# A change to a kernel

A Trainium2 kernel in Tile for eight cores. Each change is traced through the code before it is run; then its result is given, and at the end why.

## The inputs

From the reference program:

~~~python
kernel_name = 'mk_seq_preln_d1_jaxref_r4_edf942'
_drawn_inputs = setup_float32
def setup_float32(seed: int=0):
    np.random.seed(seed)
    _w = jnp.asarray
    def _L0_attn_setup():
        import jax, jax.numpy as jnp
        import numpy as np
        import math
        B, S, D = (8, 512, 256)
        def _trunc_normal(key, shape, fan_in, fan_out):
            std = math.sqrt(2.0 / (fan_in + fan_out))
            return jax.random.truncated_normal(key, -3.0, 3.0, shape, jnp.float32) * std
        key = jax.random.key(0)
        kx, kq, kk, kv, ko = jax.random.split(key, 5)
        return {'in_features': jax.random.normal(kx, (B, S, D), jnp.float32), 'Wq': _trunc_normal(kq, (D, D), D, D), 'Wk': _trunc_normal(kk, (D, D), D, D), 'Wv': _trunc_normal(kv, (D, D), D, D), 'Wo': _trunc_normal(ko, (D, D), D, D)}
    _L0_attn_in = _L0_attn_setup()
    def _L0_ffn_setup():
        import jax, jax.numpy as jnp
        import numpy as np
        E = 8
        D = 256
        H = 512
        TOP_K = 2
        key = jax.random.key(0)
        k_x, k_g, k_w1, k_w2 = jax.random.split(key, 4)
        B, S = (4, 512)
        inp = {'input': jax.random.normal(k_x, (B, S, D), dtype=jnp.float32), 'Wg': jax.random.normal(k_g, (D, E), dtype=jnp.float32) * 0.02, 'W1': jax.random.normal(k_w1, (E, D, H), dtype=jnp.float32) * 0.02, 'b1': jnp.zeros((E, H), dtype=jnp.float32), 'W2': jax.random.normal(k_w2, (E, H, D), dtype=jnp.float32) * 0.02, 'b2': jnp.zeros((E, D), dtype=jnp.float32)}
        return inp
    _L0_ffn_in = _L0_ffn_setup()
    _d = {'L0_attn_in_features': _L0_attn_in['in_features'], 'L0_attn_Wq': _L0_attn_in['Wq'], 'L0_attn_Wk': _L0_attn_in['Wk'], 'L0_attn_Wv': _L0_attn_in['Wv'], 'L0_attn_Wo': _L0_attn_in['Wo'], 'L0_ffn_Wg': _L0_ffn_in['Wg'], 'L0_ffn_W1': _L0_ffn_in['W1'], 'L0_ffn_b1': _L0_ffn_in['b1'], 'L0_ffn_W2': _L0_ffn_in['W2'], 'L0_ffn_b2': _L0_ffn_in['b2']}
    _x0 = _d['L0_attn_in_features']
    _d['L0_attn_in_features'] = jax.random.normal(jax.random.fold_in(jax.random.key(0), 1), (1, 4096, 256), dtype=_x0.dtype)
    del _x0
    return _d
def setup_float32(seed=0):
    import zlib
    import numpy as np
    out = dict(_drawn_inputs(seed))
    spreads = {'L0_ffn_b1': (0.0, 0.365), 'L0_ffn_b2': (0.0, 0.1)}
    factors = {}
    for name, (base, spread) in spreads.items():
        noise = np.random.default_rng([zlib.crc32(name.encode()), seed]).standard_normal(out[name].shape)
        drawn = base * np.exp(spread * noise) if base else spread * noise
        out[name] = jnp.asarray(drawn.astype(out[name].dtype))
    for name, factor in factors.items():
        out[name] = (out[name] * factor).astype(out[name].dtype)
    return out
def setup_inputs():
    return {k: jnp.asarray(v).astype(jnp.bfloat16) for k, v in setup_float32(0).items()}
~~~

## The kernel

This version passes the check below.

~~~python
import contextlib
import ml_dtypes
import numpy as np
import concourse.bass as bass
import concourse.tile as tile
from concourse import bass_isa, mybir
from concourse.replica_groups import get_cc_xor_peer_info
BF = mybir.dt.bfloat16
F32 = mybir.dt.float32
I32 = mybir.dt.int32
U32 = mybir.dt.uint32
ACT = mybir.ActivationFunctionType
ALU = mybir.AluOpType
AX = mybir.AxisListType
EPS = 1e-5
SCALE = 1.0 / 16.0
CAP = 56
BOUND = 70.0
def input_shard_spec():
    return {}
def kernel(tc, ins, outs):
    nc = tc.nc
    x = ins["L0_attn_in_features"][0]
    out = outs[0][0]
    pid = nc.sync.partition_id()
    p = np.arange(128)[:, None]
    mask_np = np.stack([(8 * (p % 16) + p // 16 <= 8 * np.arange(16)[None, :] + c) for c in range(8)])
    mask_tab = nc.inline_tensor(mask_np.astype(ml_dtypes.bfloat16), name="mask_tab")
    cb_np = np.concatenate(
        [
            np.eye(128),
            (p < np.arange(128)[None, :]).astype(np.float64),
            np.broadcast_to(np.arange(1, CAP + 1)[None, :], (128, CAP)),
            np.broadcast_to(np.arange(8)[None, :], (128, 8)),
        ],
        axis=1,
    )
    cb_tab = nc.inline_tensor(cb_np.astype(ml_dtypes.bfloat16), name="cb_tab")
    st = contextlib.ExitStack()
    with st:
        const = st.enter_context(tc.sbuf_pool(name="const", bufs=1))
        work = st.enter_context(tc.sbuf_pool(name="work", bufs=3))
        ptp = st.enter_context(tc.sbuf_pool(name="ptp", bufs=4))
        ps_s = st.enter_context(tc.psum_pool(name="ps_s", bufs=3))
        ps_o = st.enter_context(tc.psum_pool(name="ps_o", bufs=1))
        ps_t = st.enter_context(tc.psum_pool(name="ps_t", bufs=3))
        xq = const.tile([128, 4, 256], BF, name="xq")
        xqv = x.rearrange("(j p c) d -> p j c d", p=128, c=8)
        for js in (slice(0, 1), slice(1, 4)):
            nc.sync.dma_start(out=xq[:, js].unsqueeze(2), in_=xqv[:, js, bass.ds(pid, 1), :])
        EN = mybir.EngineType
        order = tc.manual_schedule(engines={EN.PE, EN.Pool, EN.SP})
        order.__enter__()
        start = tc.manual_schedule(engines={EN.PE, EN.Pool, EN.DVE, EN.Activation})
        start.__enter__()
        epst = const.tile([128, 1], F32, name="epst")
        nc.vector.memset(epst[:], EPS)
        nc.scalar.preload_act_table_set("natural_log_exp_and_others")
        cb = const.tile([128, 128 + 128 + CAP + 8], BF, name="cb")
        wts = {n: const.tile([128, 2, 256], BF, name=n) for n in ("Wq", "Wk", "Wv", "Wo")}
        def load_w(eng, n):
            eng.dma_start(out=wts[n][:], in_=ins["L0_attn_" + n].rearrange("(t p) d -> p t d", p=128))
        load_w(nc.scalar, "Wq")
        load_w(nc.scalar, "Wk")
        nc.scalar.dma_start(out=cb[:], in_=cb_tab[:, :])
        mask = const.tile([128, 16], BF, name="mask")
        nc.sync.dma_start(out=mask[:], in_=mask_tab[bass.ds(pid, 1), :, :].rearrange("o p i -> (o p) i"))
        ident = cb[:, 0:128]
        upper = cb[:, 128:256]
        iota_c = cb[:, 256:256 + CAP]
        iota8 = cb[:, 256 + CAP:264 + CAP]
        wg = const.tile([128, 2, 8], BF, name="wg")
        nc.sync.dma_start(out=wg[:], in_=ins["L0_ffn_Wg"].rearrange("(t p) e -> p t e", p=128))
        b1r = const.tile([32, 128], BF, name="b1r")
        nc.sync.dma_start(out=b1r[:], in_=ins["L0_ffn_b1"].rearrange("e (t p) -> (e t) p", p=128))
        b2 = const.tile([8, 256], BF, name="b2")
        load_w(nc.sync, "Wv")
        load_w(nc.sync, "Wo")
        nc.sync.dma_start(out=b2[:], in_=ins["L0_ffn_b2"][:, :])
        w1 = const.tile([128, 8, 2, 512], BF, name="w1")
        w2 = const.tile([128, 8, 4, 256], BF, name="w2")
        w1v = ins["L0_ffn_W1"].rearrange("e (t p) h -> p e t h", p=128)
        w2v = ins["L0_ffn_W2"].rearrange("e (t p) d -> p e t d", p=128)
        xnq = [const.tile([128, 256], BF, name="xnq%d" % j) for j in range(4)]
        parts = [(0, 0, 4), (0, 4, 4), (1, 0, 8), (2, 0, 8), (3, 0, 8)]
        xnqT = [const.tile([128, 16, 2, w], BF, name="xnqT%d_%d" % (j, a)) for j, a, w in parts]
        vn = [const.tile([128, w, 256], BF, name="vn%d_%d" % (j, a)) for j, a, w in parts]
        xnT = [const.tile([128, 8, 32 * w], BF, name="xnT%d_%d" % (j, a)) for j, a, w in parts]
        def key_tile(g):
            n = g // 4 if g < 8 else 1 + g // 8
            return n, g - 8 * parts[n][0] - parts[n][1], parts[n][2]
        dense = {}
        def lay_dense(eng, g0, g1):
            n, a, w = key_tile(g0)
            xk = const.tile([128, 2, g1 - g0, 128], BF, name="xk%d" % g0)
            for k in range(2):
                src = xnT[n][:].rearrange("p r (b k a) -> p k a r b", k=2, a=w)[:, k, a:a + g1 - g0]
                eng.tensor_copy(xk[:, k].rearrange("p a (r b) -> p a r b", b=16), src)
            dense.update((g, xk[:, :, g - g0]) for g in range(g0, g1))
        def key_T(g, k):
            if g in dense:
                return dense[g][:, k]
            n, a, w = key_tile(g)
            return xnT[n][:].rearrange("p r (b f) -> p (r b) f", f=2 * w)[:, :, w * k + a]
        def key_rows(g, d):
            n, a, w = key_tile(g)
            return vn[n][:, a, 128 * d:128 * d + 128]
        qT = [const.tile([128, 2, 256], BF, name="qT%d" % h) for h in range(2)]
        res = [const.tile([128, 256], BF, name="res%d" % j) for j in range(4)]
        late = const.tile([128, 4, 8, 256], BF, name="late")
        flags = const.tile([1, 8, 8], F32, name="flags")
        every = [const.tile([128, 8, 256], BF, name="every%d" % j) for j in range(4)]
        cc = st.enter_context(tc.collective(replica_groups=[list(range(8))], shared_outs=[v[:] for v in vn + xnT + every + [late, flags]], sems=17))
        def rsqrt(y, v, n):
            ve = work.tile([128, n], F32, name="nv%d" % n)
            nc.scalar.activation(ve[:], v, ACT.Ln, bias=epst[:])
            nc.scalar.activation(y, ve[:], ACT.Exp, scale=-0.5)
        def ln(dst, src, js):
            n = len(js)
            stats = work.tile([128, n, 6], F32, name="stats%d" % n)
            mv = work.tile([128, n, 2], F32, name="mv%d" % n)
            rstd = work.tile([128, n], F32, name="rstd%d" % n)
            for i, j in enumerate(js):
                nc.vector.bn_stats(out=stats[:, i, :], in_=src(j))
                nc.vector.bn_aggr(out=mv[:, i, :], in_=stats[:, i, :])
            rsqrt(rstd[:], mv[:, :, 1], n)
            for i, j in enumerate(js):
                nc.vector.tensor_scalar(out=dst(j), in0=src(j), scalar1=mv[:, i, 0:1], scalar2=rstd[:, i:i + 1], op0=ALU.subtract, op1=ALU.mult)
        warm = const.tile([128, 512], BF, name="warm")
        nc.vector.memset(warm[:], 0.0)
        pw = ps_s.tile([128, 512], F32, name="pw", tag="s")
        def warm_up(n):
            for _ in range(n):
                nc.tensor.matmul(pw[:], lhsT=warm[:, 0:128], rhs=warm[:], start=True, stop=True)
        warm_up(6)
        stats = const.tile([128, 4, 6], F32, name="statsq")
        mv = const.tile([128, 4, 2], F32, name="mvq")
        std = const.tile([128, 4], F32, name="stdq")
        rstd = const.tile([128, 4], F32, name="rstdq")
        M = const.tile([128, 2, 256], BF, name="M")
        def stat(j):
            nc.vector.bn_stats(out=stats[:, j, :], in_=xq[:, j, :])
        def aggr(j):
            nc.vector.bn_aggr(out=mv[:, j, :], in_=stats[:, j, :])
        def root(js):
            nc.scalar.activation(std[:, js], mv[:, js, 1], ACT.Ln, bias=epst[:])
            nc.scalar.activation(rstd[:, js], std[:, js], ACT.Exp, scale=-0.5)
        def norm(j):
            nc.vector.tensor_scalar(out=xnq[j][:], in0=xq[:, j, :], scalar1=mv[:, j, 0:1], scalar2=rstd[:, j:j + 1], op0=ALU.subtract, op1=ALU.mult)
        def turn(j, warm=0, between=lambda: None):
            pt = ps_t.tile([128, 2, 128], BF, name="ptq", tag="t")
            for a in range(2):
                nc.tensor.transpose(pt[:, a, :], xnq[j][:, 128 * a:128 * a + 128], ident)
            warm_up(warm)
            for n, (jn, a, w) in enumerate(parts):
                if jn == j:
                    if a:
                        between()
                    nc.vector.tensor_copy(xnqT[n][:].rearrange("p b k a -> p k a b"), pt[:, :, 16 * a:16 * (a + w)].rearrange("p k (a b) -> p k a b", b=16))
                    if a == 0:
                        nc.vector.memset(xnq[j][:, 255:256], 1.0)
                    inc = cc.remote_dma_broadcast_einops(xnT[n][:], xnqT[n][:].rearrange("p b k a -> p (b k a)"), remote_sem=cc.sems[n], repeat="R p f -> S p R f")
                    own = {0: 5, 1: 6, 2: 16}
                    if n in own:
                        cc.wait_inc(cc.sems[n], inc, acquire=[xnT[n][:]])
                    vsem = cc.sems[own.get(n, n)]
                    inc2 = cc.remote_dma_broadcast_einops(
                        vn[n][:], xnq[j][16 * a:16 * (a + w), :], remote_sem=vsem, repeat="R (a b) d -> S (R b) a d", sizes=dict(a=w, b=16)
                    )
                    if n in own:
                        cc.wait_inc(vsem, inc2, acquire=[vn[n][:]])
                    else:
                        cc.wait_inc(vsem, inc + inc2, acquire=[xnT[n][:], vn[n][:]])
        def query(j):
            pt = ps_t.tile([128, 2, 128], F32, name="ptq2", tag="t")
            for n, (jn, a0, w) in enumerate(parts):
                if jn == j:
                    for a in range(2):
                        for k in range(2):
                            nc.tensor.matmul(pt[:, a, 16 * a0:16 * (a0 + w)], lhsT=M[:, k, 128 * a:128 * a + 128], rhs=xnqT[n][:, :, k, :].rearrange("p b a -> p a b"), start=(k == 0), stop=(k == 1))
            nc.scalar.copy(qT[j // 2][:, :, 128 * (j % 2):128 * (j % 2) + 128], pt[:])
        pm_ = ps_t.tile([128, 2, 256], F32, name="pm_", tag="t")
        for a in range(2):
            for k in range(2):
                nc.tensor.matmul(pm_[:, a, :], lhsT=wts["Wq"][:, k, 128 * a:128 * a + 128], rhs=wts["Wk"][:, k, :], start=(k == 0), stop=(k == 1))
        warm_up(2)
        stat(0)
        aggr(0)
        root(slice(0, 1))
        stat(1)
        aggr(1)
        nc.scalar.copy(M[:], pm_[:])
        root(slice(1, 2))
        norm(0)
        stat(2)
        aggr(2)
        root(slice(2, 3))
        turn(0, warm=1, between=lambda: norm(1))
        turn(1)
        query(0)
        query(1)
        norm(2)
        stat(3)
        turn(2)
        aggr(3)
        warm_up(1)
        wvl = const.tile([128, 2, 1], F32, name="wvl")
        wvd = const.tile([128, 2, 256], BF, name="wvd")
        Wov = const.tile([128, 2, 257], BF, name="Wov")
        WoT = const.tile([128, 2, 256], BF, name="WoT")
        b1t = const.tile([128, 32], F32, name="b1t")
        nb1 = const.tile([128, 32], F32, name="nb1")
        def make_wvd():
            nc.vector.tensor_copy(wvl[:], wts["Wv"][:, :, 255:256])
            for k in range(2):
                nc.vector.tensor_scalar(out=wvd[:, k, :], in0=wts["Wv"][:, k, :], scalar1=wvl[:, k, :], scalar2=None, op0=ALU.subtract)
        def make_wov0():
            ptw = ps_t.tile([128, 2, 256], BF, name="ptw", tag="t")
            for a in range(2):
                for b in range(2):
                    nc.tensor.transpose(ptw[:, a, 128 * b:128 * b + 128], wts["Wo"][:, b, 128 * a:128 * a + 128], ident)
            nc.vector.tensor_copy(WoT[:], ptw[:])
        def make_wov1():
            pt = ps_t.tile([128, 2, 256], F32, name="ptv", tag="t")
            for a in range(2):
                for k in range(2):
                    nc.tensor.matmul(pt[:, a, :], lhsT=wvd[:, k, 128 * a:128 * a + 128], rhs=WoT[:, k, :], start=(k == 0), stop=(k == 1))
            nc.vector.tensor_copy(Wov[:, :, 0:256], pt[:])
            nc.gpsimd.memset(Wov[:, 0, 256:257], 0.0)
            nc.gpsimd.tensor_copy(Wov[:, 1, 256:257], ident[:, 127:128])
            ptb = ps_t.tile([128, 32], BF, name="ptb", tag="t")
            nc.tensor.transpose(ptb[:], b1r[:], ident[:32, :32])
            nc.vector.tensor_copy(b1t[:], ptb[:])
            nc.gpsimd.tensor_scalar(out=nb1[:], in0=b1t[:], scalar1=-1.0, scalar2=None, op0=ALU.mult)
        ones = const.tile([128, 128], BF, name="ones")
        nc.gpsimd.memset(ones[:], 1.0)
        over = const.tile([128, 36], BF, name="over")
        flag = const.tile([1, 8], F32, name="flag")
        flagf = const.tile([1, 8], F32, name="flagf")
        flagi = const.tile([1, 1], I32, name="flagi")
        def check_queries(h):
            qsq = work.tile([128, 2, 256], BF, name="qsq")
            nc.gpsimd.tensor_tensor(out=qsq[:], in0=qT[h][:], in1=qT[h][:], op=ALU.mult)
            yield
            pn = ps_t.tile([128, 2], F32, name="pn", tag="t")
            for t in range(2):
                for k in range(2):
                    nc.tensor.matmul(pn[:, t:t + 1], lhsT=qsq[:, k, 128 * t:128 * t + 128], rhs=ones[:, 0:1], start=(k == 0), stop=(k == 1))
            nc.vector.tensor_scalar(out=over[:, 2 * h:2 * h + 2], in0=pn[:], scalar1=BOUND * BOUND, scalar2=None, op0=ALU.is_gt)
            yield
        def send_flags():
            pf = ps_t.tile([128, 36], F32, name="pf", tag="t")
            nc.tensor.matmul(pf[:], lhsT=ones[:], rhs=over[:], start=True, stop=True)
            nc.vector.reduce_max(flag[:, 0:1], pf[0:1, :], axis=AX.X)
            nc.gpsimd.tensor_copy(flag[:, 1:8], flag[:, 0:1].to_broadcast([1, 7]))
            inc = cc.remote_dma_broadcast_einops(flags[:], flag[:], remote_sem=cc.sems[8], repeat="R p f -> S p R f")
            cc.wait_inc(cc.sems[8], inc, acquire=[flags[:]])
        def read_flags():
            nc.gpsimd.tensor_tensor(out=flagf[:, 0:4], in0=flags[:, 0:4, 0], in1=flags[:, 4:8, 0], op=ALU.add)
            nc.gpsimd.tensor_tensor(out=flagf[:, 4:6], in0=flagf[:, 0:2], in1=flagf[:, 2:4], op=ALU.add)
            nc.gpsimd.tensor_tensor(out=flagf[:, 6:7], in0=flagf[:, 4:5], in1=flagf[:, 5:6], op=ALU.add)
            nc.gpsimd.tensor_scalar(out=flagi[:], in0=flagf[:, 6:7], scalar1=0.0, scalar2=None, op0=ALU.is_gt)
        OT = [const.tile([128, 2, 256], BF, name="OT%d" % h) for h in range(2)]
        o = {}
        marks = {}
        def spans(h, g):
            c0, c1 = (max(0, 16 * (g + gi - 16 * h)) for gi in range(2))
            return (c0, c0), (c1, 256)
        def qk(h, g, late=False):
            if g == 0:
                o[h] = ps_o.tile([128, 2, 256], F32, name="oacc%d" % h, tag="o%d" % h)
            s = ps_s.tile([128, 512], F32, name="s")
            for gi, (c, at) in enumerate(spans(h, g)):
                for k in range(2):
                    mm = nc.tensor.matmul(s[:, at:at + 256 - c], lhsT=key_T(g + gi, k), rhs=qT[h][:, k, c:], start=(k == 0), stop=(k == 1))
                    marks.setdefault((h, g), mm)
            pT = ptp.tile([128, 512], BF, name="pT")
            (c0, _), (c1, _) = spans(h, g)
            nc.scalar.activation(pT[:, c0:512 - c1], s[:, c0:512 - c1], ACT.Exp, scale=SCALE)
            if not late:
                hide(h, g, pT)
            return pT
        def hide(h, g, pT):
            if g >= 16 * h:
                for c, at in spans(h, g):
                    with tc.high_priority() if h == 1 else contextlib.nullcontext():
                        nc.vector.tensor_mul(pT[:, at:at + 16], pT[:, at:at + 16], mask[:])
        def pv(h, g, pT):
            last = 14
            for gi, (c, at) in enumerate(spans(h, g)):
                for d in range(2):
                    nc.tensor.matmul(o[h][:, d, c:], lhsT=key_rows(g + gi, d), rhs=pT[:, at:at + 256 - c], start=(g + gi + d == 0), stop=(g == last and gi + d == 2))
            if g == last and h == 0:
                finish(0)
        def finish(h):
            nc.scalar.copy(OT[h][:, :, 0:128], o[h][:, :, 0:128])
            (nc.scalar.copy if h else nc.vector.tensor_copy)(OT[h][:, :, 128:256], o[h][:, :, 128:256])
        x2 = [const.tile([128, 2, 256], F32, name="x2_%d" % h) for h in range(2)]
        xn2 = [const.tile([128, 2, 256], BF, name="xn2_%d" % h) for h in range(2)]
        G = [const.tile([128, 2, 8, CAP], BF, name="G%d" % h) for h in range(2)]
        ST = [const.tile([128, 2, 4, 128], BF, name="ST%d" % h) for h in range(2)]
        Y = const.tile([128, 4, 2, 256], BF, name="Y")
        htb = [const.tile([128, 4, 2, 64], BF, name="ht%d" % i) for i in range(8)]
        Gsb = [const.tile([128, 4, 2, 64], BF, name="Gs%d" % i) for i in range(4)]
        xg = [const.tile([128, 2, 4, 4, CAP], BF, name="xg%d" % h) for h in range(2)]
        def route_stages(h):
            v = {}
            def project(t):
                v["pj", t] = pt = ps_t.tile([128, 257], F32, name="pj", tag="t")
                for k in range(2):
                    nc.tensor.matmul(pt[:], lhsT=OT[h][:, k, 128 * t:128 * t + 128], rhs=Wov[:, k, :], start=(k == 0), stop=(k == 1))
            def residual():
                rs = work.tile([128, 2], F32, name="rs")
                for t in range(2):
                    nc.vector.reciprocal(rs[:, t:t + 1], v["pj", t][:, 256:257])
                for t in range(2):
                    nc.vector.scalar_tensor_tensor(out=x2[h][:, t, :], in0=v["pj", t][:, 0:256], scalar=rs[:, t:t + 1], in1=xq[:, 2 * h + t, :], op0=ALU.mult, op1=ALU.add)
            def stats2():
                v["stats"] = work.tile([128, 2, 6], F32, name="stats2")
                v["mv"] = work.tile([128, 2, 2], F32, name="mv2")
                for t in range(2):
                    nc.vector.bn_stats(out=v["stats"][:, t, :], in_=x2[h][:, t, :])
                for t in range(2):
                    nc.vector.bn_aggr(out=v["mv"][:, t, :], in_=v["stats"][:, t, :])
            def root2():
                v["rstd"] = work.tile([128, 2], F32, name="rstd2")
                rsqrt(v["rstd"][:], v["mv"][:, :, 1], 2)
            def norm2():
                for t in range(2):
                    nc.vector.tensor_scalar(out=xn2[h][:, t, :], in0=x2[h][:, t, :], scalar1=v["mv"][:, t, 0:1], scalar2=v["rstd"][:, t:t + 1], op0=ALU.subtract, op1=ALU.mult)
            def transposes():
                pt = ps_t.tile([128, 2, 2, 128], BF, name="ptx", tag="t")
                for t in range(2):
                    for k in range(2):
                        nc.tensor.transpose(pt[:, k, t, :], xn2[h][:, t, 128 * k:128 * k + 128], ident)
                v["xT"] = work.tile([128, 2, 2, 128], BF, name="xT")
                nc.vector.tensor_copy(v["xT"][:], pt[:])
            def logits():
                pl = ps_t.tile([128, 2, 8], F32, name="pl", tag="t")
                for t in range(2):
                    for k in range(2):
                        nc.tensor.matmul(pl[:, t, :], lhsT=v["xT"][:, k, t, :], rhs=wg[:, k, :], start=(k == 0), stop=(k == 1))
                lg = pl
                v["lg"] = lg
            def choose():
                lg = v["lg"]
                m8 = work.tile([128, 2, 8], F32, name="m8")
                i8 = work.tile([128, 2, 8], U32, name="i8")
                for t in range(2):
                    nc.vector.max(out=m8[:, t, :], in_=lg[:, t, :])
                for t in range(2):
                    nc.vector.max_index(out=i8[:, t, :], in_max=m8[:, t, :], in_values=lg[:, t, :])
                oh = work.tile([128, 2, 2, 8], F32, name="oh")
                nc.vector.tensor_tensor(
                    out=oh[:], in0=iota8.unsqueeze(1).unsqueeze(1).to_broadcast([128, 2, 2, 8]), in1=i8[:, :, 0:2].unsqueeze(3).to_broadcast([128, 2, 2, 8]), op=ALU.is_equal
                )
                mk = work.tile([128, 2, 8], BF, name="mk")
                nc.vector.tensor_add(mk[:], oh[:, :, 0, :], oh[:, :, 1, :])
                v.update(m8=m8, oh=oh, mk=mk)
            def slots():
                v["pp"] = ps_t.tile([128, 2, 8], F32, name="pp", tag="t")
                nc.tensor.matmul(v["pp"][:], lhsT=upper, rhs=v["mk"][:], start=True, stop=True)
            def place():
                pp = v["pp"]
                pm = work.tile([128, 2, 8], BF, name="pm")
                nc.vector.scalar_tensor_tensor(out=pm[:], in0=pp[:], scalar=1.0, in1=v["mk"][:], op0=ALU.add, op1=ALU.mult)
                nc.gpsimd.tensor_scalar(out=over[:, 4 + 16 * h:20 + 16 * h], in0=pm[:].rearrange("p t e -> p (t e)"), scalar1=float(CAP), scalar2=None, op0=ALU.is_gt)
                v["pm"] = pm
            def spread(t):
                nc.vector.tensor_tensor(out=G[h][:, t], in0=iota_c.unsqueeze(1).to_broadcast([128, 8, CAP]), in1=v["pm"][:, t].unsqueeze(2).to_broadcast([128, 8, CAP]), op=ALU.is_equal)
            def soft():
                m8 = v["m8"]
                dl = work.tile([128, 2], F32, name="dl")
                nc.vector.tensor_sub(dl[:], m8[:, :, 1], m8[:, :, 0])
                z = work.tile([128, 2], F32, name="z")
                nc.scalar.activation(z[:], dl[:], ACT.Exp)
                v["z"] = z
            def sum_soft():
                v["s1"] = work.tile([128, 2], F32, name="s1")
                nc.vector.tensor_scalar(out=v["s1"][:], in0=v["z"][:], scalar1=1.0, scalar2=None, op0=ALU.add)
            def invert():
                nc.vector.reciprocal(v["s1"][:], v["s1"][:])
            def weigh():
                v["s2"] = work.tile([128, 2], F32, name="s2")
                nc.vector.tensor_mul(v["s2"][:], v["s1"][:], v["z"][:])
            def scores():
                oh = v["oh"]
                scb = work.tile([128, 2, 8], BF, name="scb")
                sa = work.tile([128, 2, 8], F32, name="sa")
                sb = work.tile([128, 2, 8], F32, name="sb")
                nc.gpsimd.tensor_tensor(out=sa[:], in0=oh[:, :, 0, :], in1=v["s1"][:].unsqueeze(2).to_broadcast([128, 2, 8]), op=ALU.mult)
                nc.gpsimd.tensor_tensor(out=sb[:], in0=oh[:, :, 1, :], in1=v["s2"][:].unsqueeze(2).to_broadcast([128, 2, 8]), op=ALU.mult)
                nc.gpsimd.tensor_tensor(out=scb[:], in0=sa[:], in1=sb[:], op=ALU.add)
                v["scb"] = scb
                v["Gs"] = []
                for t in range(2):
                    Gs = Gsb[2 * h + t]
                    Gv = G[h][:, t].rearrange("p (k u) c -> p k u c", u=2)
                    sv = scb[:, t].rearrange("p (k u) -> p k u", u=2)
                    for u in range(2):
                        nc.gpsimd.tensor_tensor(out=Gs[:, :, u ^ t, 0:CAP], in0=Gv[:, :, u, :], in1=sv[:, :, u:u + 1].to_broadcast([128, 4, CAP]), op=ALU.mult)
                        nc.gpsimd.tensor_copy(Gs[:, :, u ^ t, CAP:CAP + 2], sv[:, :, u:u + 1].to_broadcast([128, 4, 2]))
                    v["Gs"].append(Gs)
            def gather(t):
                for k in range(2):
                    early = not h or not t
                    v["pg", t, k] = pg = (ps_t if early else ps_s).tile([128, 4, 2, CAP], F32, name="pgt" if early else "pg", tag="t" if early else "s")
                    nc.tensor.matmul(pg[:], lhsT=xn2[h][:, t, 128 * k:128 * k + 128], rhs=G[h][:, t], start=True, stop=True)
            def take(t):
                for k in range(2):
                    dst = xg[h][:, k, :, 0:4:3, :] if t == 0 else xg[h][:, k, :, 1:3, :]
                    (nc.vector.tensor_copy if k == 0 and (t or not h) else nc.scalar.copy)(dst, v["pg", t, k][:])
            def scatter(t):
                ptS = ps_t.tile([128, 4, 128], BF, name="ptS", tag="t")
                for k in range(4):
                    nc.tensor.transpose(ptS[:, k, :], v["Gs"][t][:, k].rearrange("p u c -> p (u c)"), ident)
                v["ptS", t] = ptS
            def store(t):
                nc.scalar.copy(ST[h][:, t], v["ptS", t][:])
            return v, dict(
                project=project, residual=residual, stats=stats2, root=root2, norm=norm2, transposes=transposes, logits=logits, choose=choose,
                slots=slots, place=place, spread=spread, soft=soft, sum=sum_soft, invert=invert, weigh=weigh, scores=scores, gather=gather, take=take, scatter=scatter, store=store,
            )
        po, hts, pys = {}, {}, {}
        for z in htb + Gsb:
            nc.gpsimd.memset(z[:], 0.0)
        nc.gpsimd.memset(Y[:], 0.0)
        b2v = ins["L0_ffn_b2"].rearrange("(o k t) d -> o k t d", o=1, t=2)
        nc.sync.dma_start(out=Y[CAP + 1:CAP + 2], in_=b2v)
        for t in range(2):
            nc.sync.dma_start(out=Y[64 + CAP + 1:64 + CAP + 2, :, t, :], in_=b2v[:, :, 1 - t, :])
        def up(i):
            h, e = divmod(i, 8)
            k, u = divmod(e, 2)
            ht = htb[e]
            ph = ps_s.tile([128, 4, 2, CAP], F32, name="ph", tag="s")
            for m in range(4):
                for d in range(2):
                    nc.tensor.matmul(ph[:, m], lhsT=w1[:, e, d, 128 * m:128 * m + 128], rhs=xg[h][:, d, k, 2 * u:2 * u + 2, :], start=(d == 0), stop=(d == 1))
            hts[i] = ht, ph
        def relu(i):
            e = i % 8
            ht, ph = hts[i]
            nc.vector.tensor_tensor(out=ht[:, :, :, 0:CAP], in0=ph[:], in1=nb1[:, 4 * e:4 * e + 4].unsqueeze(2).unsqueeze(3).to_broadcast([128, 4, 2, CAP]), op=ALU.max)
        def b1_slots():
            for e in range(8):
                nc.gpsimd.tensor_copy(htb[e][:, :, :, CAP:CAP + 1], b1t[:, 4 * e:4 * e + 4].unsqueeze(2).unsqueeze(3).to_broadcast([128, 4, 2, 1]))
        def down(i):
            h, e = divmod(i, 8)
            pys[i] = []
            for c in (slice(0, 256),) if i < 15 else (slice(0, 192), slice(192, 256)):
                py = ps_t.tile([128, c.stop - c.start], F32, name="py", tag="t")
                for m in range(4):
                    nc.tensor.matmul(py[:], lhsT=hts[i][0][:, m].rearrange("p t c -> p (t c)"), rhs=w2[:, e, m, c], start=(m == 0), stop=(m == 3))
                pys[i].append((c, py))
        def evict(i):
            k, u = divmod(i % 8, 2)
            for n, (c, py) in enumerate(pys[i]):
                for t in range(2):
                    b = 64 * (t ^ u)
                    (nc.vector.tensor_copy if n else nc.scalar.copy)(Y[b:b + CAP + 1, k, t, c], py[b:b + CAP + 1, :])
        def combine(h, k):
            if k == 0:
                po[h] = [ps_o.tile([128, 256], F32, name="po%d" % t, tag="o%d" % t) for t in range(2)]
            for t in range(2):
                nc.tensor.matmul(po[h][t][:], lhsT=ST[h][:, t, k, :], rhs=Y[:, k, t, :], start=(k == 0), stop=(k == 3))
            if k == 3:
                for t in range(2):
                    nc.vector.tensor_add(res[2 * h + t][:], po[h][t][:], x2[h][:, t, :])
                if h == 0:
                    inc = sum(cc.remote_dma_broadcast_einops(every[j][:], res[j][:], remote_sem=cc.sems[7], repeat="R p d -> S p R d") for j in range(2))
                    cc.wait_inc(cc.sems[7], inc, acquire=[every[j][:] for j in range(2)])
                    for j in range(2):
                        nc.sync.dma_start(out=ov[j], in_=every[j][:])
        pieces = [(2, slice(0, 32)), (2, slice(32, 80)), (2, slice(80, 128)), (3, slice(0, 48)), (3, slice(48, 96)), (3, slice(96, 128))]
        def gather_rank0():
            for arm in tc.SwitchCoreId([EN.Pool, EN.SP], n=128):
                r = arm.logical % 8
                to = get_cc_xor_peer_info(arm.logical, r, node_id_4=arm.node_id_4)
                for n, (j, q) in enumerate(pieces if r else ()):
                    cc.remote_dma(every[j][q, r, :], res[j][q, :], remote_sem=cc.sems[10 + n], pid=to.peer_pid, routing_id=to.peer_routing_id, dma_engine_mask=to.peer_dma_mask)
                if r == 0:
                    for j in (2, 3):
                        nc.sync.dma_start(out=ov[j][:, 0], in_=res[j][:])
                    for n, (j, q) in enumerate(pieces):
                        inc = sum(bin(get_cc_xor_peer_info(arm.logical + q, q, node_id_4=arm.node_id_4).peer_dma_mask).count("1") for q in range(1, 8))
                        cc.wait_inc(cc.sems[10 + n], inc, acquire=[every[j][q, 1:8]])
                        nc.sync.dma_start(out=ov[j][q, 1:8], in_=every[j][q, 1:8])
        ov = out.rearrange("(j p c) d -> j p c d", p=128, c=8)
        pairs = [(0, 0), (0, 2), (0, 4), (0, 6), (0, 8), (1, 0), (1, 2), (0, 10), (0, 12), (0, 14)] + [(1, g) for g in (4, 16, 6, 18, 8, 20, 10, 22, 24, 12, 26, 28, 30, 14)]
        rA = route_stages(0)[1]
        rB = route_stages(1)[1]
        ops = dict(gather_rank0=gather_rank0, finish=finish, up=up, relu=relu, down=down, evict=evict, combine=combine, send_flags=send_flags, read_flags=read_flags)
        ops.update(("A" + n, f) for n, f in rA.items())
        ops.update(("B" + n, f) for n, f in rB.items())
        def steps_of(text):
            for one in text.replace("\n", ",").split(","):
                if one.strip():
                    n, *a = one.split()
                    yield n, *map(int, a)
        def run(text):
            for n, *a in steps_of(text):
                ops[n](*a)
        def load_experts():
            for e in range(8):
                for dd in (nc.sync.dma_start(out=w1[:, e], in_=w1v[:, e]), nc.sync.dma_start(out=w2[:, e], in_=w2v[:, e])):
                    tc.add_manual_dep(dd.ins, marks[(1, 6)].ins.name, mybir.DependencyInfo(mybir.DependencyClass.Sync, mybir.DependencyReason.DATA), reason="weights after the exchange")
        chk = [check_queries(h) for h in range(2)]
        hooks = {
            0: [lambda: turn(3), lambda: query(2), lambda: hide(*pairs[LOOK], pts[LOOK])], 2: [make_wvd], 3: [make_wov0, lambda: lay_dense(nc.vector, 12, 16)], 12: [lambda: lay_dense(nc.gpsimd, 26, 32)], 5: [make_wov1], 6: [lambda: next(chk[0])], 7: [lambda: next(chk[1]), b1_slots], 11: [lambda: next(chk[0]), lambda: next(chk[1])],
            10: [lambda: run("Aproject 0, Aproject 1, Aresidual, Astats, Aroot, Anorm")],
            13: [lambda: run("Atransposes")], 14: [lambda: run("Alogits, Achoose, Asoft")], 15: [load_experts],
            18: [lambda: run("Agather 0, Atake 0")], 19: [lambda: run("Agather 1, Atake 1")], 21: [lambda: run("Ascatter 0, Astore 0")], 22: [lambda: run("up 0, Ascatter 1, Astore 1")],
        }
        inner = {16: [lambda: run("Aslots, Aplace, Aspread 0, Asum, Aspread 1, Ainvert")], 17: [lambda: run("Aweigh, Ascores")]}
        LOOK = 3
        pts = {}
        pts[0] = qk(*pairs[0])
        root(slice(3, 4))
        norm(3)
        pts[1] = qk(*pairs[1])
        pts[2] = qk(*pairs[2])
        for i in range(len(pairs)):
            ahead = lambda: pts.update({i + LOOK: qk(*pairs[i + LOOK], late=i == 0)}) if i + LOOK < len(pairs) else None
            if i in (1, 2):
                pv(*pairs[i], pts.pop(i))
                if i == 1:
                    query(3)
                ahead()
            else:
                ahead()
                for f in inner.get(i, []):
                    f()
                pv(*pairs[i], pts.pop(i))
            for f in hooks.get(i, []):
                f()
            if i == 1:
                start.__exit__(None, None, None)
            if i == 13:
                loop = tc.manual_schedule(engines={EN.DVE})
                loop.__enter__()
        loop.__exit__(None, None, None)
        tail = tc.manual_schedule(engines={EN.PE, EN.Pool, EN.DVE, EN.Activation})
        tail.__enter__()
        run("""
            relu 0, finish 1, up 1, relu 1, up 2, relu 2, Bproject 0, Bproject 1, Bresidual
            down 0, evict 0, up 3, down 1, evict 1, Bstats, down 2
            up 4, relu 3, Broot, evict 2, Bnorm, combine 0 0, down 3, evict 3, relu 4, Btransposes
            up 5, relu 5, down 4, evict 4, Blogits, Bchoose, Bsoft
            up 6, relu 6, down 5, evict 5, combine 0 1, Bslots, Bplace, Bspread 0, Bspread 1
            up 7, down 6, evict 6, Bgather 0, Btake 0, relu 7, Bgather 1, Btake 1, Bsum, Binvert, Bweigh, Bscores, down 7, evict 7, combine 0 2
            up 8, relu 8, up 9, relu 9, combine 0 3, up 10, down 8, evict 8, down 9, evict 9, relu 10
            Bscatter 0, Bstore 0, up 11, relu 11, down 10, evict 10, Bscatter 1, Bstore 1, send_flags
            up 12, relu 12, down 11, evict 11, combine 1 0
            up 13, relu 13, down 12, evict 12, combine 1 1, read_flags
            up 14, relu 14, up 15, relu 15, down 13, evict 13
            down 14, evict 14, down 15, combine 1 2, evict 15, combine 1 3, gather_rank0
        """)
        tail.__exit__(None, None, None)
        order.__exit__(None, None, None)
        rx = {}
        def safe_half(h, sl, sl1):
            mneg = sl1.tile([128, 16], F32, name="mneg")
            nc.vector.tensor_scalar(out=mneg[:], in0=mask[:], scalar1=1.0, scalar2=1e30, op0=ALU.subtract, op1=ALU.mult)
            mx = sl1.tile([128, 256], F32, name="mx")
            mall = sl1.tile([128, 256], F32, name="mall")
            oo = [ps_o.tile([128, 256], F32, name="so%d" % d, tag="o%d" % d) for d in range(2)]
            def masked(g):
                c0 = max(0, 16 * (g - 16 * h))
                s = ps_s.tile([128, 256], F32, name="sx", tag="s")
                for k in range(2):
                    nc.tensor.matmul(s[:, c0:], lhsT=key_T(g, k), rhs=qT[h][:, k, c0:], start=(k == 0), stop=(k == 1))
                sd = sl.tile([128, 256], F32, name="sd")
                nc.vector.tensor_copy(sd[:, c0:], s[:, c0:])
                if g >= 16 * h:
                    nc.vector.tensor_add(sd[:, c0:c0 + 16], sd[:, c0:c0 + 16], mneg[:])
                return c0, sd
            last = 16 * h + 15
            for g in range(last + 1):
                c0, sd = masked(g)
                if g == 0:
                    nc.vector.tensor_copy(mx[:], sd[:])
                else:
                    nc.vector.tensor_max(mx[:, c0:], mx[:, c0:], sd[:, c0:])
            nc.gpsimd.partition_all_reduce(mall[:], mx[:], 128, bass_isa.ReduceOp.max)
            for g in range(last + 1):
                c0, sd = masked(g)
                nc.vector.tensor_sub(sd[:, c0:], sd[:, c0:], mall[:, c0:])
                pT = sl.tile([128, 256], BF, name="pTx")
                nc.scalar.activation(pT[:, c0:], sd[:, c0:], ACT.Exp, scale=SCALE)
                for d in range(2):
                    nc.tensor.matmul(oo[d][:, c0:], lhsT=key_rows(g, d), rhs=pT[:, c0:], start=(g == 0), stop=(g == last))
            for d in range(2):
                nc.vector.tensor_copy(OT[h][:, d, :], oo[d][:])
            v, r = route_stages(h)
            for n, *a in steps_of("project 0,project 1,residual,stats,root,norm,transposes,logits,choose,slots,place,spread 0,spread 1,soft,sum,invert,weigh,scores"):
                r[n](*a)
            pts = ps_t.tile([8, 2, 128], BF, name="ptsx", tag="t")
            for t in range(2):
                nc.tensor.transpose(pts[:, t, :], v["scb"][:, t, :], ident)
            scT = sl1.tile([8, 2, 128], BF, name="scT")
            nc.vector.tensor_copy(scT[:], pts[:])
            scf = sl1.tile([128, 2, 8], F32, name="scf")
            nc.vector.tensor_copy(scf[:], v["scb"][:])
            for t in range(2):
                pb = ps_t.tile([128, 256], F32, name="pb", tag="t")
                nc.tensor.matmul(pb[:], lhsT=scT[:, t, :], rhs=b2[:], start=True, stop=True)
                nc.vector.tensor_add(x2[h][:, t, :], x2[h][:, t, :], pb[:])
            for e in range(8):
                ht = sl.tile([128, 4, 256], BF, name="htx")
                for m in range(4):
                    ph = ps_s.tile([128, 256], F32, name="phx", tag="s")
                    for d in range(2):
                        nc.tensor.matmul(ph[:], lhsT=w1[:, e, d, 128 * m:128 * m + 128], rhs=v["xT"][:, d].rearrange("p t q -> p (t q)"), start=(d == 0), stop=(d == 1))
                    nc.scalar.activation(ht[:, m, :], ph[:], ACT.Relu, bias=b1t[:, 4 * e + m:4 * e + m + 1])
                for t in range(2):
                    py = ps_t.tile([128, 256], F32, name="pyx", tag="t")
                    for m in range(4):
                        nc.tensor.matmul(py[:], lhsT=ht[:, m, 128 * t:128 * t + 128], rhs=w2[:, e, m, :], start=(m == 0), stop=(m == 3))
                    nc.vector.scalar_tensor_tensor(out=x2[h][:, t, :], in0=py[:], scalar=scf[:, t, e:e + 1], in1=x2[h][:, t, :], op0=ALU.mult, op1=ALU.add)
            for t in range(2):
                rx[2 * h + t] = sl1.tile([128, 256], BF, name="rx%d" % (2 * h + t))
                nc.vector.tensor_copy(rx[2 * h + t][:], x2[h][:, t, :])
        unsafe = nc.values_load(flagi[:], min_val=0, max_val=1)
        with tc.If(unsafe == 1):
            with tc.sbuf_pool(name="sl", bufs=3) as sl, tc.sbuf_pool(name="sl1", bufs=1) as sl1:
                for h in range(2):
                    safe_half(h, sl, sl1)
                inc = sum(cc.remote_dma_broadcast_einops(late[:, j], rx[j][:], remote_sem=cc.sems[9], repeat="R p d -> S p R d") for j in range(4))
                cc.wait_inc(cc.sems[9], inc, acquire=[late[:]])
                nc.sync.dma_start(out=out.rearrange("(j p c) d -> p j c d", p=128, c=8), in_=late[:])
~~~

## The check

Each version is built for the chip and then run in the instruction-level simulator with its race detector on. The run must end, and the outputs must be finite and agree with the reference within bounds. A version can fail by a data race, a semaphore race, a deadlock, NaN or inf, wrong values, a read of memory that it has not written, or a refusal by the build. The simulator fills memory that was never written with NaN and refuses most reads of bytes that still belong to an earlier tile. Tile gives a tile its slot at its first write; tiles of one tag take their slots in the order in which the code first writes them, while other ready work may be reordered; a deadlock over slots is found when the kernel is built.

## Change 1, to the kernel above

~~~diff
--- before.py
+++ after.py
@@ -375,23 +375,18 @@
                 z = work.tile([128, 2], F32, name="z")
                 nc.scalar.activation(z[:], dl[:], ACT.Exp)
                 v["z"] = z
-            def sum_soft():
-                v["s1"] = work.tile([128, 2], F32, name="s1")
-                nc.vector.tensor_scalar(out=v["s1"][:], in0=v["z"][:], scalar1=1.0, scalar2=None, op0=ALU.add)
-            def invert():
-                nc.vector.reciprocal(v["s1"][:], v["s1"][:])
+            def scores():
+                oh, z = v["oh"], v["z"]
+                den = work.tile([128, 2], F32, name="den")
+                num = work.tile([128, 2, 8], F32, name="num")
+                scb = work.tile([128, 2, 8], BF, name="scb")
+                nc.gpsimd.tensor_scalar(out=den[:], in0=z[:], scalar1=1.0, scalar2=-1.0, op0=ALU.add, op1=ALU.pow)
+                nc.gpsimd.tensor_tensor(out=num[:], in0=oh[:, :, 1, :], in1=z[:].unsqueeze(2).to_broadcast([128, 2, 8]), op=ALU.mult)
+                nc.gpsimd.tensor_tensor(out=num[:], in0=num[:], in1=oh[:, :, 0, :], op=ALU.add)
+                nc.gpsimd.tensor_tensor(out=scb[:], in0=num[:], in1=den[:].unsqueeze(2).to_broadcast([128, 2, 8]), op=ALU.mult)
+                v["scb"] = scb
             def weigh():
-                v["s2"] = work.tile([128, 2], F32, name="s2")
-                nc.vector.tensor_mul(v["s2"][:], v["s1"][:], v["z"][:])
-            def scores():
-                oh = v["oh"]
-                scb = work.tile([128, 2, 8], BF, name="scb")
-                sa = work.tile([128, 2, 8], F32, name="sa")
-                sb = work.tile([128, 2, 8], F32, name="sb")
-                nc.gpsimd.tensor_tensor(out=sa[:], in0=oh[:, :, 0, :], in1=v["s1"][:].unsqueeze(2).to_broadcast([128, 2, 8]), op=ALU.mult)
-                nc.gpsimd.tensor_tensor(out=sb[:], in0=oh[:, :, 1, :], in1=v["s2"][:].unsqueeze(2).to_broadcast([128, 2, 8]), op=ALU.mult)
-                nc.gpsimd.tensor_tensor(out=scb[:], in0=sa[:], in1=sb[:], op=ALU.add)
-                v["scb"] = scb
+                scb = v["scb"]
                 v["Gs"] = []
                 for t in range(2):
                     Gs = Gsb[2 * h + t]
@@ -419,7 +414,7 @@
                 nc.scalar.copy(ST[h][:, t], v["ptS", t][:])
             return v, dict(
                 project=project, residual=residual, stats=stats2, root=root2, norm=norm2, transposes=transposes, logits=logits, choose=choose,
-                slots=slots, place=place, spread=spread, soft=soft, sum=sum_soft, invert=invert, weigh=weigh, scores=scores, gather=gather, take=take, scatter=scatter, store=store,
+                slots=slots, place=place, spread=spread, soft=soft, weigh=weigh, scores=scores, gather=gather, take=take, scatter=scatter, store=store,
             )
         po, hts, pys = {}, {}, {}
         for z in htb + Gsb:
@@ -512,7 +507,7 @@
             13: [lambda: run("Atransposes")], 14: [lambda: run("Alogits, Achoose, Asoft")], 15: [load_experts],
             18: [lambda: run("Agather 0, Atake 0")], 19: [lambda: run("Agather 1, Atake 1")], 21: [lambda: run("Ascatter 0, Astore 0")], 22: [lambda: run("up 0, Ascatter 1, Astore 1")],
         }
-        inner = {16: [lambda: run("Aslots, Aplace, Aspread 0, Asum, Aspread 1, Ainvert")], 17: [lambda: run("Aweigh, Ascores")]}
+        inner = {16: [lambda: run("Aslots, Aplace, Aspread 0, Aspread 1, Ascores, Aweigh")]}
         LOOK = 3
         pts = {}
         pts[0] = qk(*pairs[0])
@@ -546,9 +541,9 @@
             relu 0, finish 1, up 1, relu 1, up 2, relu 2, Bproject 0, Bproject 1, Bresidual
             down 0, evict 0, up 3, down 1, evict 1, Bstats, down 2
             up 4, relu 3, Broot, evict 2, Bnorm, combine 0 0, down 3, evict 3, relu 4, Btransposes
-            up 5, relu 5, down 4, evict 4, Blogits, Bchoose, Bsoft
+            up 5, relu 5, down 4, evict 4, Blogits, Bchoose, Bsoft, Bscores
             up 6, relu 6, down 5, evict 5, combine 0 1, Bslots, Bplace, Bspread 0, Bspread 1
-            up 7, down 6, evict 6, Bgather 0, Btake 0, relu 7, Bgather 1, Btake 1, Bsum, Binvert, Bweigh, Bscores, down 7, evict 7, combine 0 2
+            up 7, down 6, evict 6, Bgather 0, Btake 0, relu 7, Bgather 1, Btake 1, Bweigh, down 7, evict 7, combine 0 2
             up 8, relu 8, up 9, relu 9, combine 0 3, up 10, down 8, evict 8, down 9, evict 9, relu 10
             Bscatter 0, Bstore 0, up 11, relu 11, down 10, evict 10, Bscatter 1, Bstore 1, send_flags
             up 12, relu 12, down 11, evict 11, combine 1 0
@@ -593,7 +588,7 @@
             for d in range(2):
                 nc.vector.tensor_copy(OT[h][:, d, :], oo[d][:])
             v, r = route_stages(h)
-            for n, *a in steps_of("project 0,project 1,residual,stats,root,norm,transposes,logits,choose,slots,place,spread 0,spread 1,soft,sum,invert,weigh,scores"):
+            for n, *a in steps_of("project 0,project 1,residual,stats,root,norm,transposes,logits,choose,slots,place,spread 0,spread 1,soft,scores"):
                 r[n](*a)
             pts = ps_t.tile([8, 2, 128], BF, name="ptsx", tag="t")
             for t in range(2):
~~~

### Trace

1. The hunks in order.
- Hunk 1 removes `sum_soft`, `invert`, and the old `weigh` and `scores`. A new `scores` computes `den`, `num` and `scb` on Pool. A new `weigh` holds the old Gs loop and reads `v["scb"]`. Work tags `s1`, `s2`, `sa`, `sb` go and `den` [128,2] F32 and `num` [128,2,8] F32 come. No PSUM bank and no semaphore of `cc` appears.
- Hunk 2 drops `sum` and `invert` from the stage dictionary.
- Hunk 3 makes `inner` one entry at 16, ending "Aspread 1, Ascores, Aweigh"; the entry at 17 goes.
- Hunk 4 puts Bscores after Bsoft, and "Bsum, Binvert, Bweigh, Bscores" becomes "Bweigh".
- Hunk 5 makes the safe path end "soft,scores" without weigh.

2. Names. Does any caller still ask for a removed stage? `ops` is filled from `rA.items()` and `rB.items()`, so Asum, Ainvert, Bsum and Binvert vanish. In the printed text they occurred only at inner 16, in the tail text and in the safe list, and all three are edited. `hooks` uses project, residual, stats, root, norm, transposes, logits, choose, soft, gather, take, scatter and store, all still present. `v["s1"]` and `v["s2"]` were read only in the deleted bodies. Every name resolves.

3. Order of setting the dictionary entries. `scores` needs `v["oh"]` and `v["z"]`. For half 0, choose and soft run at hook 14 and scores at inner 16. For half 1 the text is "Blogits, Bchoose, Bsoft, Bscores". In the safe list choose and soft precede scores. `weigh` needs `v["scb"]` and G: half 0 has Aspread 0, Aspread 1, Ascores, Aweigh; half 1 has Bscores two text lines above Bweigh, and Bspread 0 and 1 one line above. `scatter` needs `v["Gs"]`: A uses it at hooks 21 and 22, after 16, and B two lines after Bweigh. Order holds.

4. The safe path without weigh. What follows reads `v["scb"]` (transpose, scf copy), `v["xT"]`, `x2` and `b2`; `v["Gs"]` is not touched there. So leaving weigh out drops only writes to Gsb which nothing there consumes.

5. Arithmetic. Before: s1 = 1/(1+z), s2 = s1·z, scb = oh0·s1 + oh1·s2. Now den = (z + 1) pow −1, num = oh1·z, then num + oh0, and scb = num·den.
- For the top expert oh0=1, oh1=0: num = 1, scb = den = 1/(1+z).
- For the second: num = z, scb = z/(1+z).
- For the other six: 0.

If max_index named the same expert twice, num would be 1+z, giving 1; the old sum gave the same. Operand order of pow: does `scalar2=-1.0, op1=ALU.pow` raise the result to −1, or raise −1 to it? The earlier `op0=ALU.subtract, scalar1=mean` computes in minus scalar, so the tensor side is the left operand and the base is 1+z. z = exp(m1−m0) with m1 ≤ m0 lies in (0,1], so the base lies in (1,2]: no zero base, no infinity. The rounding is fp32 followed by one bf16 write, as before.

6. Legality of the operands on Pool. `den`, `z`, `num`, `oh` and `scb` are all work tiles in SBUF; GpSimd cannot reach PSUM, and none is in PSUM. Note `lg` is PSUM, but scores does not read it. Shapes: oh[:, :, 1, :] is [128,2,8]; z unsqueezed is broadcast to [128,2,8]; den likewise. Broadcast operands of this shape stood in the removed `sa` line. The one new thing is `ALU.pow` in a GpSimd tensor_scalar. The Trainium skill does not say which ALU ops GpSimd's tensor_scalar takes; it describes the engine as software kernels on DSP cores. This remains the open risk of refusal. No activation table is involved, since the op is not on ScalarE.

7. In-place `num`: out and in0 are the same access pattern, element for element, so each element is read before it is overwritten. Could another Q7 core's share be stale? The Trainium skill's GPSIMD page warns about an instruction reading partitions a different core wrote. Here every instruction covers partitions 0–127 with the same partition in and out, so core k reads only its own 16. The four steps form a chain den / num / num / scb, and Tile tracks the dependencies between them as well.

8. Slots in `work`, bufs=3. `den`, `num`, `scb`, `z` and `oh` are each written for A, for B, then for safe h=0 and h=1: four writes to three slots. The fourth takes A's slot.
- A's den and num are last read by A's scb instruction.
- A's scb is last read by Aweigh.
- A's z and oh are last read by Ascores.

All of these are issued on Pool long before the If. Does B's longer-lived scb collide? B is the second of three slots; the third is the safe h=0 tile. No slot wait can point forward. Space shrinks: s1 and s2 (8 bytes each) and sa and sb (64 each) become one 8 and one 64, times three.

9. Pool queue, half 0. Neighbours by code order: lay_dense 26–32 at hook 12, then at 16 the `over` write of Aplace, the four scores ops, eight mult/copy pairs of Aweigh, then tail work. Aweigh waits for G[0][:,0] and G[0][:,1] on DVE. Those wait for pm, which waits for PE's slots matmul, issued before Aspread in the same inner call. DVE is in manual order from i=13: place, spread 0, spread 1, then the later hides. Does DVE wait on Pool in there? The former Ainvert and mul sat on DVE; now none of these DVE ops reads scb or den. PE first needs the result of Pool's Aweigh at Ascatter 0 (hook 21). The chain runs one way: no cycle.

10. Pool queue, half 1. Bscores sits before Bplace's `over` write. It waits for z from ACT, whose manual order is evict 4 then the Exp of Bsoft, and for oh on DVE. evict 4 waits for down 4 on PE, already issued. While Pool waits there, nothing on PE, DVE or ACT needs Pool until Bscatter 0; `relu` uses nb1 and b1_slots was hook 7. Bweigh waits for Bspread 0 and 1, both earlier on DVE. Then send_flags and read_flags keep their places.

11. Removed DVE work. s1's reciprocal and the multiply carried no explicit waits and released no PSUM tile: `pp` is released by place and `pl` by max_index, as before. The `t` tag order is untouched, since scores and weigh allocate none.

12. Gs contents. A writes Gsb[0] and [1], B writes [2] and [3]; columns 0:56 get G times score and 56:58 get the score twice, while 58:64 remain from the memset. sv now comes from scb through `v`, with the same layout and bf16 dtype. ST receives the same columns.

13. Weighing: data flow, slots, queue order and values all close. The riskiest new access is Bscores' Pool read of `z`, written by `nc.scalar.activation(z[:], dl[:], ACT.Exp)` earlier in the manual ACT order. It is tracked by Tile and closed by "Bsoft, Bscores" in the text. The remaining doubt is refusal of pow on GpSimd, which no printed line shows. The forecast is a pass, with H the next most likely.

Verdict before the run: it passes the check (chance of passing: 86 in 100).

### Result

The version was refused by the build.

~~~text
AssertionError: tensor_scalar on nc.gpsimd: op0=add and op1=pow must each be one of bypass, add, subtract, mult, max, min, is_equal, is_gt, is_ge, is_le, is_lt, the Pool engine's TENSOR_SCALAR op set (neuron-cc: NCC_IXCG966 "Instruction engine check failed (Pool)"; a bit-vector op pair is a Vector-engine-only form there, NCC_IBIR766). not_equal and the bit-vector ops run on nc.vector.tensor_scalar; divide, pow, mod and abs_max on neither engine's tensor_scalar
~~~

## Trying a fix

Step 6 left this risk open: the `den` line in `scores` pairs `op0=add` with `op1=pow`, and the message excludes pow from `tensor_scalar` on both engines. The repair must form 1/(1+z): Pool keeps the add, and `nc.vector.reciprocal`, already used on `s1`, inverts `den`.

~~~diff
--- before.py
+++ after.py
@@ -381,5 +381,6 @@
                 num = work.tile([128, 2, 8], F32, name="num")
                 scb = work.tile([128, 2, 8], BF, name="scb")
-                nc.gpsimd.tensor_scalar(out=den[:], in0=z[:], scalar1=1.0, scalar2=-1.0, op0=ALU.add, op1=ALU.pow)
+                nc.gpsimd.tensor_scalar(out=den[:], in0=z[:], scalar1=1.0, scalar2=None, op0=ALU.add)
+                nc.vector.reciprocal(den[:], den[:])
                 nc.gpsimd.tensor_tensor(out=num[:], in0=oh[:, :, 1, :], in1=z[:].unsqueeze(2).to_broadcast([128, 2, 8]), op=ALU.mult)
                 nc.gpsimd.tensor_tensor(out=num[:], in0=num[:], in1=oh[:, :, 0, :], op=ALU.add)
~~~

Both remaining operations are forms the passing kernel uses, and 1/(1+z) is unchanged. The new risk is DVE waiting for Pool's add. That add waits for `z`, whose inputs come from earlier DVE work, and for earlier Pool work such as `lay_dense` and `Aweigh`, whose DVE inputs are also earlier. No cycle appears, and `den` keeps its three slots. A pass is likely, with a hidden second refusal as the main doubt. Chance of passing: 91 in 100.

The patched version passed the check.

The run confirms that this check accepts the sum on Pool followed by `nc.vector.reciprocal`; the patched version was not run on a chip. It cures the fault and keeps the regrouped scores, but gives up an all-Pool `scores`: DVE now waits for Pool's add. Putting that add on Vector too would avoid this wait. The forecast's "forms the passing kernel uses" is false for the add: that kernel has it only in a Vector `tensor_scalar`.

## Why change 1 failed

The rule that decides the case is that each op of a Pool `tensor_scalar` must belong to that engine's TENSOR_SCALAR set. It comes from the build's own message, and it concerns the op pair, not values, shapes or order. The kernel above met it by using no power at all: `sum_soft` formed 1+z and `invert` took the reciprocal, both on Vector.

On a chip. The build refuses this version, so no program exists and nothing reaches a chip.

The trace in hindsight. Step 6 singled out the right op, "The one new thing is `ALU.pow` in a GpSimd tensor_scalar", but left it open; step 13 then weighed it below a pass without a line that admits pow. Every other Pool `tensor_scalar` in the kernel uses `ALU.mult` or `ALU.is_gt`, and the author had inverted with `nc.vector.reciprocal`. That absence is a warning, not a proof. Step 6's "The one new thing" is also too narrow: `ALU.add` in a Pool `tensor_scalar` is new here too, though the message permits it.

Step 5's arithmetic for pow could not bear on legality. Step 9 miscounts Aweigh: two values of `t` by two of `u` make four mult/copy pairs, which is eight instructions, not eight pairs; the queue argument does not depend on it. Its remark that none of the DVE ops reads `den` does not carry over to the patched version, where the reciprocal does. That read still closes no cycle, since Pool's add needs only `z` and earlier work. The runs showed no second fault.

To carry over. When a change adds or alters a Pool `tensor_scalar`, with one op or two, check each op against the engine's permitted set; an op such as pow that no `tensor_scalar` in the kernel uses needs positive support before a pass is forecast.
